# A change to a kernel

A Trainium2 kernel in raw Bass. Each change is traced through the code before it is run; then its result is given, and at the end why.

## The inputs

From the reference program:

~~~python
kernel_name = 'mk_gnn_resnorm_d2_gnn_r8_1b3ecb'
~~~

The reference program's inputs, by name, type and shape:

~~~text
x: float32 [6250, 256]
src: int32 [200000]
dst: int32 [200000]
edge_weight: float32 [200000]
node_vec: float32 [6250]
L0_gnn_gat_w: float32 [256, 256]
L0_gnn_gat_a_src: float32 [4, 64]
L0_gnn_gat_a_tgt: float32 [4, 64]
L0_gnn_gat_b: float32 [256]
L0_gnn_ln_local_g: float32 [256]
L0_gnn_ln_local_b: float32 [256]
L0_gnn_ln_global_g: float32 [256]
L0_gnn_ln_global_b: float32 [256]
L0_gnn_ln2_g: float32 [256]
L0_gnn_ln2_b: float32 [256]
L0_gnn_in_proj_w: float32 [512, 256]
L0_gnn_conv_w: float32 [256, 4]
L0_gnn_conv_b: float32 [256]
L0_gnn_x_proj_w: float32 [48, 256]
L0_gnn_dt_proj_w: float32 [256, 16]
L0_gnn_dt_proj_b: float32 [256]
L0_gnn_A_log: float32 [256, 16]
L0_gnn_D_param: float32 [256]
L0_gnn_out_proj_w: float32 [256, 256]
L0_gnn_wl: float32 [256, 256]
L0_gnn_wg: float32 [256, 256]
L0_gnn_ff1_w: float32 [512, 256]
L0_gnn_ff1_b: float32 [512]
L0_gnn_ff2_w: float32 [256, 512]
L0_gnn_ff2_b: float32 [256]
L1_gnn_W: float32 [256, 256]
L1_gnn_b: float32 [256]
L1_gnn_gamma: float32 [256]
L1_gnn_beta: float32 [256]
~~~

## The kernel

This version passes the check below. Parts that the changes do not touch are left out, as marked.

~~~python
from contextlib import ExitStack
import concourse.bass as bass
from concourse import mybir
F32 = mybir.dt.float32
BF16 = mybir.dt.bfloat16
I32 = mybir.dt.int32
ALU = mybir.AluOpType
ACT = mybir.ActivationFunctionType
AX = mybir.AxisListType
N, E, D = 6250, 200000, 256
HEADS, HD = 4, 64
TP = 125
TILES = N // TP
KB = 8
EDGES_SB = KB * TP
NSB = E // EDGES_SB
W = 48
NA = N + W + 6
ROW = D + HEADS
DSTATE, DCONV, DTR = 16, 4, 16
CH = 500
CT = CH // TP
NCH = -(-N // CH)
NP = NCH * CH
HI, LO = 98, 64
NHIST = HI * LO
SPLITS = 3
EPS = 1e-5
NEG = -3.0e38
class Link:
    def __init__(self, eng, sem):
        self.eng, self.sem, self.n = eng, sem, 0
# ... lines 33 to 36 left out
    def restart(self):
        self.eng.sem_clear(self.sem)
        self.n = 0
# ... lines 40 to 42 left out
    def sb(self, name, shape, dt=F32):
        return self.stack.enter_context(self.nc.sbuf_tensor(self.prefix + name, shape, dt))
    def ps(self, name, shape, dt=F32):
        return self.stack.enter_context(self.nc.psum_tensor(self.prefix + name, shape, dt))
    def sem(self, name):
        self.sems.append(self.nc.alloc_semaphore(self.prefix + name))
        return self.sems[-1]
# ... lines 50 to 52 left out
def rsqrt(v, link, out, value, half, square):
    MAGIC, STEPS = float(0x5F3759DF), 3
    link(v.tensor_scalar(out.bitcast(I32), value.bitcast(I32), 1, None, ALU.logical_shift_right))
    v.tensor_scalar(half, value, -0.5, None, ALU.mult)
    link(v.tensor_scalar(out.bitcast(I32), out.bitcast(I32), -1.0, MAGIC, ALU.mult, ALU.add))
    for _ in range(STEPS):
        link(v.tensor_tensor(square, out, out, ALU.mult))
        link(v.tensor_tensor(square, square, half, ALU.mult))
        link(v.scalar_tensor_tensor(out, square, 1.5, out, ALU.add, ALU.mult))
def tables_block(nc, A, S, K):
    G = 5
    GN = G * TP
    HC = 16
    HSTEPS = E // TP // HC
    with ExitStack() as stack:
        M = Parts(nc, stack, "tab_")
# ... lines 69 to 95 left out
        const_in, weights_in, dst_in, src_in = (M.sem(n) for n in ("const_in", "weights_in", "dst_in", "src_in"))
# ... lines 97 to 104 left out
        link_v, pad_ready, pad_out = M.sem("link_v"), M.sem("pad_ready"), M.sem("pad_out")
# ... lines 106 to 121 left out
                def step(i, last):
                    for par in range(2):
                        sp.wait_ge(proj_copied, i * (2 * G) + (par + 1) * G)
                        sp.dma_start(rows_dram[bass.ds(i * 2 + par, 1)].rearrange("a p j c -> (a p) j c"),
                                     rows[:, par, :, 0:ROW]).then_inc(rows_out[par], 16)
                        sp.wait_ge(rows_maxed, i * 2 + par + 1)
                        sp.dma_start(scores_dram[bass.ds(i * 2 + par, 1)].rearrange("a p j c -> (a p) j c"),
                                     split[:, par].rearrange("p j s h -> p j (s h)")).then_inc(scores_out[par], 16)
                        if not last:
                            sp.dma_start(xt[:, par], xT[:, :, bass.ds((i * 2 + par + 2) * GN, GN)]).then_inc(xt_in[par], 16)
# ... lines 132 to 163 left out
                def step(i, first):
                    for par in range(2):
                        pe.wait_ge(xt_in[par], (i + 1) * 16)
                        for j in range(G):
                            if not (first and par == 0):
                                pe.wait_ge(proj_copied, i * (2 * G) + (par - 1) * G + j + 1)
                            for k in range(2):
                                last = nc.tensor.matmul(psr[j][:, :], xt[:, par, k, j * TP:(j + 1) * TP], waug[:, k],
                                                        start=(k == 0), stop=(k == 1))
                            last.then_inc(proj_done, 1)
# ... lines 174 to 194 left out
                def step(i, first):
                    for par in range(2):
                        if not first:
                            act.wait_ge(rows_out[par], i * 16)
                            act.wait_ge(scores_out[par], i * 16)
                            act.wait_ge(rows_maxed, i * 2 + par - 1)
                        for j in range(G):
                            act.wait_ge(proj_done, i * (2 * G) + par * G + j + 1)
                            act.copy(rows[:, par, j], psr[j][:, :]).then_inc(proj_copied, 1)
# ... lines 204 to 261 left out
def ranks_block(nc, A, S, K):
    PADT = (NP - N) // TP
    with ExitStack() as stack:
        M = Parts(nc, stack, "rank_")
# ... lines 266 to 268 left out
        x_in, z_ready, z_out, rank_ready, scattered, link_v = (
            M.sem(n) for n in ("x_in", "z_ready", "z_out", "rank_ready", "scattered", "link_v"))
# ... lines 271 to 292 left out
def mamba_block(nc, A, S, K):
    ODD = [1.0 / 13, 1.0 / 11, 1.0 / 9, 1.0 / 7, 1.0 / 5, 1.0 / 3]
    with ExitStack() as stack:
        M = Parts(nc, stack, "mam_")
# ... lines 297 to 319 left out
        pos = M.sb("pos", [128, 2, CH])
# ... lines 321 to 335 left out
        params_in, x_in, x_turned, xT_ready = (M.sem(n) for n in ("params_in", "x_in", "x_turned", "xT_ready"))
# ... lines 337 to 342 left out
        y_ready, out_done, out_copied, stored = (M.sem(n) for n in ("y_ready", "out_done", "out_copied", "stored"))
        a_ready, history, init_ready, link_v, link_a = (M.sem(n) for n in ("a_ready", "history", "init_ready", "link_v", "link_a"))
        with nc.Block() as block:
            @block.sync
            def _(sp):
# ... lines 348 to 353 left out
                ys = S.ys.rearrange("(c j p) f -> c p j f", j=CT, p=TP)
                sp.dma_start(xr[:, :, :], xs[0]).then_inc(x_in, 16)
                def step(c, last):
                    if not last:
                        sp.wait_ge(x_turned, c + 1)
                        sp.dma_start(xr[:, :, :], xs[bass.ds(c + 1, 1)].rearrange("a p j f -> (a p) j f")).then_inc(x_in, 16)
                    sp.wait_ge(out_copied, (c + 1) * CT)
                    sp.dma_start(ys[bass.ds(c, 1)].rearrange("a p j f -> (a p) j f"), yrows[:, :, :]).then_inc(stored, 16)
# ... lines 362 to 534 left out
def edge_pass(nc, A, S, K, weighted):
# ... lines 536 to 543 left out
    with ExitStack() as stack:
        M = Parts(nc, stack, "gat_" if weighted else "gcn_")
# ... lines 546 to 554 left out
        psT = [M.ps(f"psT{i}", [128, 512]) for i in range(2)]
        if weighted:
# ... lines 557 to 568 left out
            emax = M.sb("emax", [TP, KB, HEADS])
# ... lines 570 to 589 left out
        link_v, ticks, credited = M.sem("link_v"), M.sem("ticks"), M.sem("credited")
        key_parts_in, key_ready, key_out, keys_in, col_done, col_copied = (
            M.sem(n) for n in ("key_parts_in", "key_ready", "key_out", "keys_in", "col_done", "col_copied"))
        rows_used = weighed if weighted else summed
        def in_rounds(eng, before, step, after):
            turns = eng.value_load(K.rounds[0:1, 0:1], min_val=1, max_val=-(-N // W))
# ... lines 596 to 607 left out
        def hold(eng, sem, value):
            eng.wait_ge(sem, value)
            eng.sem_inc(ticks, 1)
        with nc.Block() as block:
            @block.sync
            def _(sp):
                if weighted:
                    sp.dma_start(degrow[:, :], S.deg[0:N].rearrange("(t p) -> t p", p=TP)).then_inc(key_parts_in, 16)
                    sp.dma_start(noise[:, :], A.node_vec.rearrange("(t p) -> t p", p=TP)).then_inc(key_parts_in, 16)
                    sp.dma_start(tri[:, :], A.tri).then_inc(key_parts_in, 16)
# ... lines 618 to 625 left out
                def step(m, q, u):
                    s = q * 4 + u
                    n = m * 4 + u
                    hold(sp, summed, DONE(n - 4))
                    sp.dma_start(src[:, u], A.src_cols[bass.ds(s, 1)].rearrange("a p k -> (a p) k")).then_inc(src_in[u], 16)
                    sp.dma_start(dst[:, u], A.dst_cols[bass.ds(s, 1)].rearrange("a p k -> (a p) k")).then_inc(dst_in[u], 16)
                    if weighted:
                        hold(sp, b_done, DONE(n - 2))
                        at = sp.value_load(base_i[0:1, bass.ds(s, 1)], min_val=0, max_val=N)
                        sp.dma_start(dstrow[:, u % 2], A.dst[bass.ds(s * EDGES_SB, EDGES_SB)].partition_broadcast(W)
                                     ).then_inc(dstrow_in[u % 2], 16)
                        sp.dma_start(tscore[:, u % 2], S.stgt[bass.ds(at, W), :]).then_inc(tscore_in[u % 2], 16)
                in_rounds(sp, before, step, nothing)
                if weighted:
                    sp.wait_ge(emax_ready, 1)
                    sp.dma_start(S.emax.rearrange("(p a) -> p a", a=1), emax1[:, :]).then_inc(emax_out, 16)
                    sp.wait_ge(emax_out, 16)
                    sp.dma_start(emaxall[:, :], S.emax.partition_broadcast(TP)).then_inc(emax_in, 16)
            @block.gpsimd
            def _(pool):
                pool.wait_ge(credited, 1)
                def step(m, q, u):
                    s = q * 4 + u
                    hold(pool, src_in[u], (m + 1) * 16)
                    hold(pool, rows_used, DONE(m * 4 + u - 4))
                    for k in range(KB):
                        pool.indirect_dma_start(rows[:, u, k, :], None, table,
                                                bass.IndirectOffsetOnAxis(ap=src[:, u, k:k + 1], axis=0)).then_inc(rows_in[u], 16)
                in_rounds(pool, nothing, step, nothing)
            @block.tensor
            def _(pe):
                if weighted:
                    pe.wait_ge(key_ready, 1)
                    nc.tensor.transpose(psT[0][0:TP, 0:TILES], keyrow[:, :],
                                        K.ident[0:TILES, 0:TILES]).then_inc(col_done, 1)
# ... lines 661 to 699 left out
            def _(act):
                if weighted:
                    act.wait_ge(col_done, 1)
                    act.copy(keycol[:, :], psT[0][0:TP, 0:TILES]).then_inc(col_copied, 1)
                act.wait_ge(credited, 1)
                def copy_sums(n, u):
                    act.wait_ge(summed, DONE(n))
                    act.wait_ge(turned, DONE(n - 2))
                    act.copy(part[:, u % 2], psA[u % 2][:, 0:cols]).then_inc(copied, 1)
                def step(m, q, u):
                    n = m * 4 + u
                    if weighted:
                        act.wait_ge(scored, DONE(n))
                        act.wait_ge(summed, DONE(n - 2))
                        act.activation(wrows[:, u % 2, :, D:ROW], expo[:, u % 2], ACT.Exp).then_inc(w_ready, 1)
                    if not (isinstance(q, int) and q == 0 and u == 0):
                        copy_sums(n - 1, (u - 1) % 4)
# ... lines 717 to 720 left out
            def _(v):
# ... lines 722 to 767 left out
                def scores(m, s, u):
# ... lines 769 to 779 left out
                    v.tensor_tensor(expo[:, u % 2], score[:, :, :], bound[:, :, :], ALU.subtract).then_inc(scored, 1)
                    link(v.tensor_tensor(masked[:, :, :], score[:, :, :], outside[:, u].unsqueeze(2).to_broadcast([TP, KB, HEADS]), ALU.add))
                    link(v.tensor_tensor(emax[:, :, :], emax[:, :, :], masked[:, :, :], ALU.max))
                def window(s):
                    return v.value_load(base_i[0:1, bass.ds(s, 1)], min_val=0, max_val=N)
                def add_sums(m, u, at):
                    n = m * 4 + u
                    hold(v, turned, DONE(n))
                    there = K.sums[:, :, bass.ds(at, W)]
                    if weighted:
                        v.tensor_tensor(K.den[:, bass.ds(at, W)], K.den[:, bass.ds(at, W)], psT[u % 2][0:HEADS + 1, 2 * W:3 * W], ALU.add)
                    v.tensor_tensor(there, there, psT[u % 2][:, 0:2 * W].rearrange("p (k w) -> p k w", k=2), ALU.add).then_inc(added, 1)
                    hold(v, added, DONE(n))
                def weigh(m, s, u):
                    v.wait_ge(w_ready, DONE(m * 4 + u))
                    v.tensor_tensor(wrows[:, u % 2, :, 0:D].rearrange("p k (h f) -> p k h f", h=HEADS),
                                    rows[:, u, :, 0:D].rearrange("p k (h f) -> p k h f", h=HEADS),
                                    wrows[:, u % 2, :, D:ROW].unsqueeze(3).to_broadcast([TP, KB, HEADS, HD]), ALU.mult).then_inc(weighed, 1)
                def before(r):
                    link.restart()
                    select(r * QUADS, 0, 0)
                    select(r * QUADS, 1, 1)
                    if weighted:
                        hold(v, keys_in, (r + 1) * 16)
                def step(m, q, u):
                    s = q * 4 + u
                    known = isinstance(s, int)
                    if u == 0:
                        link.restart()
                    if weighted:
                        scores(m, s, u)
                    if not (known and s >= NSB - 2):
                        select(m + (u + 2) // 4, s + 2, (u + 2) % 4)
                    if weighted:
                        weigh(m, s, u)
                    at = None if known and s == 0 else window(s - 1)
                    if weighted:
                        rank_piece(q, u)
                    if at is not None:
                        add_sums(m - (1 if u == 0 else 0), (u - 1) % 4, at)
                    if known and s == NSB - 1:
                        add_sums(m, u, window(s))
                def after(r):
                    link.restart()
                    link(v.tensor_scalar(base[:, :], base[:, :], float(W), float(N), ALU.add, ALU.min))
                    v.tensor_copy(base_i[:, :], base[0:1, :]).then_inc(base_ready, 1)
                in_rounds(v, before, step, after)
                if weighted:
                    link.restart()
                    v.tensor_reduce(emax1[:, :], emax[:, :, :], axis=AX.XY, op=ALU.max).then_inc(emax_ready, 1)
                    v.wait_ge(emax_in, 16)
                    link(v.tensor_reduce(K.emax[:, :], emaxall[:, :], axis=AX.X, op=ALU.max))
        M.close()
def nodes_block(nc, A, S, K):
# ... lines 834 to 839 stand in the diff
        ff1 = M.sb("ff1", [128, 2, 2 * D])
# ... lines 841 to 867 stand in the diff
        var, rstd, half, square = (M.sb(n, [TP, G]) for n in ("var", "rstd", "half", "square"))
        psR = M.ps("psR", [TP, G, 512])
        psT = M.ps("psT", [128, 2, 512])
# ... lines 871 to 892 stand in the diff
                for t, a in ((wgate[:, 0:2], A.wlT), (wgate[:, 2:4], A.wgT), (ff1[:, :, :], A.ff1_wT), (ff2[:, :, :], A.ff2_wT)):
# ... lines 894 to 997 stand in the diff
                v.wait_ge(weights_in, 96)
                def vec(n):
                    return vecs[:, n].unsqueeze(1).to_broadcast([TP, G, D])
                def layer_norm(out, t, gain=None, shift=None, signal=None):
                    for j in range(G):
                        last = v.bn_stats(stats[:, j], t[:, j])
                    link(last)
                    for j in range(G):
                        last = v.bn_aggr(mv[:, j], stats[:, j])
                    link(last)
                    link(v.tensor_scalar(var[:, :], mv[:, :, 1], EPS, None, ALU.add))
                    rsqrt(v, link, rstd[:, :], var[:, :], half[:, :], square[:, :])
                    for j in range(G):
# ... lines 1011 to 1063 stand in the diff
    CHUNKS = N // CN
    with ExitStack() as stack:
        M = Parts(nc, stack, "out_")
        w = M.sb("w", [128, 2, D])
        vec = M.sb("vec", [128, 3, 2])
        dinv = M.sb("dinv", [128, N])
        g = M.sb("g", [128, 2, CN])
        o = M.sb("o", [128, 2, N])
        stats = M.sb("stats", [128, 2, CHUNKS, 6])
        mv = M.sb("mv", [128, 2, 2])
        gain = M.sb("gain", [128, 2])
        shift = M.sb("shift", [128, 2])
        act_o = M.sb("act_o", [128, 2, CN])
        x1 = M.sb("x1", [TP, 2, D])
        res = M.sb("res", [TP, 2, D])
        stat1 = M.sb("stat1", [TP, 2, 6])
        mv1 = M.sb("mv1", [TP, 2, 2])
        y = M.sb("y", [TP, 2, D])
        var, half, square = (M.sb(n, [128, 2]) for n in ("var", "half", "square"))
        rstd = M.sb("rstd", [TP, 2])
        psO = M.ps("psO", [128, 2, 512])
        psT = M.ps("psT", [TP, 2, 512])
        weights_in, dinv_in, g_ready, o_done, scaled, o_ready = (M.sem(n) for n in ("weights_in", "dinv_in", "g_ready", "o_done", "scaled", "o_ready"))
        norm_ready, relu_ready, turned, x1_in, y_ready, stored = (M.sem(n) for n in ("norm_ready", "relu_ready", "turned", "x1_in", "y_ready", "stored"))
        stat_ready, link_v, link_a, ticks = (M.sem(n) for n in ("stat_ready", "link_v", "link_a", "ticks"))
        def hold(eng, sem, value):
            eng.wait_ge(sem, value)
            eng.sem_inc(ticks, 1)
        def chunks(eng, step):
            step(0, True)
            with eng.Fori(1, CHUNKS) as c:
                step(c, False)
        def by_chunk(dram, c):
            return dram.rearrange("(g j p) c -> g p j c", j=2, p=TP)[bass.ds(c, 1)].rearrange("a p j c -> (a p) j c")
        with nc.Block() as block:
            @block.sync
            def _(sp):
                sp.dma_start(w[:, :, :], A.gcn_w.rearrange("(k p) n -> p k n", p=128)).then_inc(weights_in, 16)
                sp.dma_start(vec[:, :, :], A.colvecs).then_inc(weights_in, 16)
                sp.dma_start(dinv[:, :], S.dinv.partition_broadcast(128)).then_inc(dinv_in, 16)
                def step(c, first):
                    if not first:
                        hold(sp, y_ready, c)
                    sp.dma_start(x1[:, :, :], by_chunk(S.x1, c)).then_inc(x1_in, 16)
                    hold(sp, y_ready, c + 1)
                    sp.dma_start(by_chunk(out, c), y[:, :, :]).then_inc(stored, 16)
                chunks(sp, step)
                sp.wait_ge(stored, 16 * CHUNKS)
            @block.tensor
            def _(pe):
                pe.wait_ge(weights_in, 32)
                def product(c, first):
                    if not first:
# ... lines 1117 to 1122 left out
                def turn(c, first):
                    hold(pe, relu_ready, c + 1)
                    if not first:
                        hold(pe, y_ready, c)
                    for j in range(2):
                        for k in range(2):
                            last = nc.tensor.transpose(psT[:, j, k * 128:(k + 1) * 128], act_o[:, k, j * TP:(j + 1) * TP], K.ident[:, :])
                    last.then_inc(turned, 1)
# ... lines 1131 to 1133 left out
            def _(act):
                def bias(c, first):
# ... lines 1136 to 1139 left out
                def relu(c, first):
# ... lines 1141 to 1144 left out
                    last.then_inc(relu_ready, 1)
                act.wait_ge(weights_in, 32)
# ... lines 1147 to 1150 left out
            def _(v):
                link = Link(v, link_v)
                v.wait_ge(dinv_in, 16)
                def scale(c, first):
                    v.wait_ge(o_done, c + 1)
                    v.tensor_tensor(o[:, :, bass.ds(c * CN, CN)], psO[:, :, 0:CN],
                                    dinv[:, bass.ds(c * CN, CN)].unsqueeze(1).to_broadcast([128, 2, CN]), ALU.mult).then_inc(scaled, 1)
# ... lines 1158 to 1170 left out
                v.tensor_tensor(shift[:, :], vec[:, 2], shift[:, :], ALU.subtract).then_inc(norm_ready, 1)
                link.restart()
                def last_norm(c, first):
# ... lines 1174 to 1185 left out
                    if not first:
                        v.wait_ge(stored, c * 16)
# ... lines 1188 to 1192 left out
def build(nc, A, out):
    S, K = Named(), Named()
    S.proj = nc.dram_tensor("proj_rows", (N, ROW), F32).ap()
    S.stgt = nc.dram_tensor("target_scores", (NA, SPLITS * HEADS), BF16).ap()
    S.smax = nc.dram_tensor("source_maxima", (TP * HEADS,), F32).ap()
    S.low = nc.dram_tensor("window_lows", (NSB,), F32).ap()
    S.span = nc.dram_tensor("superblock_widths", (NSB,), F32).ap()
    S.deg = nc.dram_tensor("out_degrees", (NHIST,), F32).ap()
    S.key = nc.dram_tensor("keys", (N,), F32).ap()
    S.rank = nc.dram_tensor("ranks", (N,), I32).ap()
    S.xs = nc.dram_tensor("ordered_rows", (NP, D), F32).ap()
    S.ys = nc.dram_tensor("mamba_rows", (NP, D), F32).ap()
    S.x1 = nc.dram_tensor("x1_rows", (N, D), F32).ap()
    S.x1d = nc.dram_tensor("x1_scaled_rows", (N, D), F32).ap()
    S.dinv = nc.dram_tensor("degree_scales", (N,), F32).ap()
    S.emax = nc.dram_tensor("score_maxima", (TP,), F32).ap()
    with ExitStack() as stack:
        P = Parts(nc, stack, "")
        K.ident = P.sb("ident", [128, 128])
        K.iota = P.sb("iota", [128, 128])
        K.pidx = P.sb("pidx", [128, 1])
        K.steps = P.sb("steps", [1, 132])
        K.low = P.sb("low", [128, NSB])
        K.smax = P.sb("smax", [TP, HEADS])
        K.rounds = P.sb("rounds", [1, 1], I32)
        K.rank = P.sb("rank", [TP, TILES], I32)
        K.smaller = P.sb("smaller", [TP, 4 * TILES])
        K.ties = P.sb("ties", [TP, TILES])
        K.sums = P.sb("sums", [128, 2, NA])
        K.den = P.sb("den", [HEADS + 1, NA])
        K.emax = P.sb("emax", [TP, 1])
# ... lines 1224 to 1232 left out
def layout(inputs):
# ... lines 1234 to 1241 left out
    halves = lambda a: np.ascontiguousarray(a.reshape(2, 128, -1).transpose(1, 0, 2))
# ... lines 1243 to 1273 left out
~~~

## The check

Each version is built for the chip and then run in the instruction-level simulator with its race detector on. The run must end, and the outputs must be finite and agree with the reference within bounds. A version can fail by a data race, a semaphore race, a deadlock, NaN or inf, wrong values, a read of memory that it has not written, or a refusal by the build. The simulator fills memory that was never written with NaN and refuses most reads of bytes that still belong to an earlier tile. The race detector takes semaphore waits and drains, with what follows from them, as order. Queue order serves between TensorE's matmuls and transposes, except in the row-tile case below; on another engine it does not order a compute instruction's write after an earlier compute instruction's read, whatever the distance. It also counts as data races, when nothing orders them, two engines on one PSUM bank and 32-partition quadrant, reads included; two matmuls from different row tiles of one tiling mode into one bank and quadrant; and two Pool instructions in which different Q7 cores both read or both write the same 16 partitions, the cores being counted from each operand's start partition. A wait on an engine's compute instruction covers its earlier compute instructions. Most reads of SBUF or PSUM bytes last written under another tensor's name are refused, padding included.

## Change 1, to the kernel above

~~~diff
--- before.py
+++ after.py
@@ -834,6 +834,9 @@
     G = 2
     GN = G * TP
     GROUPS = N // GN
+    ENTER, MIX, FEED, LEAVE = range(4)
+    TURNS = GROUPS + LEAVE
+    assert TURNS % 4 == 0
     with ExitStack() as stack:
         M = Parts(nc, stack, "node_")
         wgate = M.sb("wgate", [128, 4, D])
@@ -841,27 +844,27 @@
         ff2 = M.sb("ff2", [128, 4, D])
         ff1_b = M.sb("ff1_b", [128, 4])
         vecs = M.sb("vecs", [TP, 8, D])
-        x = M.sb("x", [TP, G, D])
-        ym = M.sb("ym", [TP, G, D])
-        tsc = M.sb("tsc", [TP, G, SPLITS, HEADS], BF16)
-        rank = M.sb("rank", [TP, G], I32)
+        x = M.sb("x", [TP, 4, G, D])
+        ym = M.sb("ym", [TP, 2, G, D])
+        tsc = M.sb("tsc", [TP, 2, G, SPLITS, HEADS], BF16)
+        rank = M.sb("rank", [TP, 2, G], I32)
         sumsT = M.sb("sumsT", [128, 2, GN])
         denT = M.sb("denT", [HEADS + 1, GN])
         eps_e = M.sb("eps_e", [TP, G, HEADS])
         den = M.sb("den", [TP, G, HEADS])
-        count = M.sb("count", [TP, G])
-        dinv = M.sb("dinv", [TP, G])
+        dinv = M.sb("dinv", [TP, 4, G])
         pre = M.sb("pre", [TP, G, D])
         low = M.sb("low", [TP, G, D])
         pos = M.sb("pos", [TP, G, D])
-        hl = M.sb("hl", [TP, G, D])
-        ha = M.sb("ha", [TP, G, D])
+        hl = M.sb("hl", [TP, 2, G, D])
+        ha = M.sb("ha", [TP, 2, G, D])
         gate = M.sb("gate", [TP, G, D])
-        h = M.sb("h", [TP, G, D])
+        h = M.sb("h", [TP, 2, G, D])
         f = M.sb("f", [TP, G, D])
-        x1 = M.sb("x1", [TP, G, D])
-        x1d = M.sb("x1d", [TP, G, D])
-        hT = M.sb("hT", [128, 4, GN])
+        x1 = M.sb("x1", [TP, 2, G, D])
+        x1d = M.sb("x1d", [TP, 2, G, D])
+        gT = M.sb("gT", [128, 4, GN])
+        hT = M.sb("hT", [128, 2, GN])
         rT = M.sb("rT", [128, 4, GN])
         stats = M.sb("stats", [TP, G, 6])
         mv = M.sb("mv", [TP, G, 2])
@@ -871,22 +874,36 @@
         psG = M.ps("psG", [TP, G, 512])
         psF = M.ps("psF", [128, 2, 512])
         GAT_B, LL_G, LL_B, LG_G, LG_B, L2_G, L2_B, FF2_B = range(8)
-        weights_in, x_in, rank_ready, ym_in = (M.sem(n) for n in ("weights_in", "x_in", "rank_ready", "ym_in"))
-        slices_ready, rows_turned, bound_ready, eps_ready = (M.sem(n) for n in ("slices_ready", "rows_turned", "bound_ready", "eps_ready"))
-        pre_ready, elu_ready, normed, hT_done, hT_ready = (M.sem(n) for n in ("pre_ready", "elu_ready", "normed", "hT_done", "hT_ready"))
+        weights_in, rank_ready = (M.sem(n) for n in ("weights_in", "rank_ready"))
+        stored = [M.sem(f"stored{i}") for i in range(2)]
+        x_in = [M.sem(f"x_in{i}") for i in range(4)]
+        tsc_in = [M.sem(f"tsc_in{i}") for i in range(2)]
+        ym_in = [M.sem(f"ym_in{i}") for i in range(2)]
+        slices_ready, rows_turned, bound_ready, eps_ready, rows_used = (
+            M.sem(n) for n in ("slices_ready", "rows_turned", "bound_ready", "eps_ready", "rows_used"))
+        pre_ready, elu_ready, normed, g_turned, g_copied = (M.sem(n) for n in ("pre_ready", "elu_ready", "normed", "g_turned", "g_copied"))
         gate_done, gate_ready, h_ready, h_turned, h_copied = (M.sem(n) for n in ("gate_done", "gate_ready", "h_ready", "h_turned", "h_copied"))
-        ff1_done, relu_ready, ff2_done, x1_ready, x1_turned, x1_copied = (M.sem(n) for n in (
-            "ff1_done", "relu_ready", "ff2_done", "x1_ready", "x1_turned", "x1_copied"))
-        stored, link_v, link_a, ticks, sums_taken = (M.sem(n) for n in ("stored", "link_v", "link_a", "ticks", "sums_taken"))
+        ff1_done, relu_ready, ff2_done, ff2_used, x1_ready, x1_turned, x1_copied = (M.sem(n) for n in (
+            "ff1_done", "relu_ready", "ff2_done", "ff2_used", "x1_ready", "x1_turned", "x1_copied"))
+        link_v, link_a, ticks = (M.sem(n) for n in ("link_v", "link_a", "ticks"))
         def hold(eng, sem, value):
             eng.wait_ge(sem, value)
             eng.sem_inc(ticks, 1)
-        def groups(eng, step):
-            step(0, True)
-            with eng.Fori(1, GROUPS) as g:
-                step(g, False)
-        def by_group(dram):
-            return dram.rearrange("(g j p) c -> g p j c", j=G, p=TP)
+        def turns(eng, turn):
+            def run(i, u):
+                known = isinstance(i, int)
+                turn(i, u, lambda lag: not known or 0 <= i - lag < GROUPS)
+            for u in range(4):
+                run(u, u)
+            with eng.Fori(1, TURNS // 4 - 1) as q:
+                for u in range(4):
+                    run(q * 4 + u, u)
+            for u in range(4):
+                run(TURNS - 4 + u, u)
+        def by_group(dram, g):
+            return dram.rearrange("(g j p) c -> g p j c", j=G, p=TP)[bass.ds(g, 1)].rearrange("a p j c -> (a p) j c")
+        def later(i, n):
+            return not isinstance(i, int) or i >= n
         with nc.Block() as block:
             @block.sync
             def _(sp):
@@ -894,104 +911,155 @@
                     sp.dma_start(t, a.rearrange("(k p) n -> p k n", p=128)).then_inc(weights_in, 16)
                 sp.dma_start(ff1_b[:, :], A.ff1_b).then_inc(weights_in, 16)
                 sp.dma_start(vecs[:, :, :], A.rowvecs.partition_broadcast(TP)).then_inc(weights_in, 16)
-                def step(g, first):
-                    if not first:
-                        hold(sp, x1_ready, g)
-                    sp.dma_start(x[:, :, :], by_group(A.x)[bass.ds(g, 1)].rearrange("a p j c -> (a p) j c")).then_inc(x_in, 16)
-                    sp.dma_start(tsc[:, :, :, :].rearrange("p j s h -> p j (s h)"), by_group(S.stgt[0:N])[bass.ds(g, 1)].rearrange("a p j c -> (a p) j c")).then_inc(x_in, 16)
-                    hold(sp, x1_ready, g + 1)
-                    sp.dma_start(by_group(S.x1)[bass.ds(g, 1)].rearrange("a p j c -> (a p) j c"), x1[:, :, :]).then_inc(stored, 16)
-                    sp.dma_start(by_group(S.x1d)[bass.ds(g, 1)].rearrange("a p j c -> (a p) j c"), x1d[:, :, :]).then_inc(stored, 16)
-                    with nc.allow_non_contiguous_dma(reason="one value a node"):
-                        sp.dma_start(by_group(S.dinv.rearrange("(n c) -> n c", c=1))[bass.ds(g, 1)].rearrange("a p j c -> (a p) j c"),
-                                     dinv[:, :].unsqueeze(2)).then_inc(stored, 16)
-                groups(sp, step)
-                sp.wait_ge(stored, 48 * GROUPS)
+                def load(g, u):
+                    sp.dma_start(x[:, u], by_group(A.x, g)).then_inc(x_in[u], 16)
+                    sp.dma_start(tsc[:, u % 2].rearrange("p j s h -> p j (s h)"), by_group(S.stgt[0:N], g)).then_inc(tsc_in[u % 2], 16)
+                load(0, 0)
+                def turn(i, u, on):
+                    if on(ENTER) and not (isinstance(i, int) and i + 1 >= GROUPS):
+                        if later(i, 1):
+                            hold(sp, bound_ready, i)
+                        if later(i, 3):
+                            hold(sp, x1_ready, i - 2)
+                        load(i + 1, (u + 1) % 4)
+                    if on(FEED):
+                        g = i - FEED
+                        hold(sp, x1_ready, g + 1)
+                        sp.dma_start(by_group(S.x1, g), x1[:, u % 2]).then_inc(stored[(u - FEED) % 2], 16)
+                        sp.dma_start(by_group(S.x1d, g), x1d[:, u % 2]).then_inc(stored[(u - FEED) % 2], 16)
+                        with nc.allow_non_contiguous_dma(reason="one value a node"):
+                            sp.dma_start(by_group(S.dinv.rearrange("(n c) -> n c", c=1), g),
+                                         dinv[:, (u - FEED) % 4].unsqueeze(2)).then_inc(stored[(u - FEED) % 2], 16)
+                turns(sp, turn)
+                sp.wait_ge(stored[0], 48 * ((GROUPS + 1) // 2))
+                sp.wait_ge(stored[1], 48 * (GROUPS // 2))
             @block.gpsimd
             def _(pool):
-                def step(g, first):
-                    if not first:
-                        hold(pool, x1_ready, g)
-                    pool.tensor_copy(rank[:, :], K.rank[:, bass.ds(g * G, G)]).then_inc(rank_ready, 1)
-                    hold(pool, rank_ready, g + 1)
-                    for j in range(G):
-                        pool.indirect_dma_start(ym[:, j, :], None, S.ys, bass.IndirectOffsetOnAxis(ap=rank[:, j:j + 1], axis=0)).then_inc(ym_in, 16)
-                groups(pool, step)
+                def turn(i, u, on):
+                    if on(ENTER):
+                        if later(i, 2):
+                            hold(pool, rows_used, i - 1)
+                        pool.tensor_copy(rank[:, u % 2], K.rank[:, bass.ds(i * G, G)]).then_inc(rank_ready, 1)
+                        hold(pool, rank_ready, i + 1)
+                        for j in range(G):
+                            pool.indirect_dma_start(ym[:, u % 2, j, :], None, S.ys,
+                                                    bass.IndirectOffsetOnAxis(ap=rank[:, u % 2, j:j + 1], axis=0)).then_inc(ym_in[u % 2], 16)
+                turns(pool, turn)
             @block.tensor
             def _(pe):
                 pe.wait_ge(weights_in, 96)
-                def step(g, first):
-                    hold(pe, slices_ready, g + 1)
-                    if not first:
-                        pe.wait_ge(x1_copied, g)
-                    for j in range(G):
-                        for half in range(2):
-                            nc.tensor.transpose(psR[:, j, half * 128:(half + 1) * 128], sumsT[:, half, j * TP:(j + 1) * TP], K.ident[:, :])
-                        last = nc.tensor.transpose(psR[:, j, D:D + HEADS + 1], denT[:, j * TP:(j + 1) * TP], K.ident[0:HEADS + 1, 0:HEADS + 1])
-                    last.then_inc(rows_turned, 1)
-                    hold(pe, normed, g + 1)
-                    for j in range(G):
-                        for k in range(4):
-                            row = (hl, ha)[k // 2][:, j, (k % 2) * 128:(k % 2 + 1) * 128]
-                            last = nc.tensor.transpose(psT[:, k // 2, (k % 2) * GN + j * TP:(k % 2) * GN + (j + 1) * TP], row, K.ident[0:TP, 0:TP])
-                    last.then_inc(hT_done, 1)
-                    hold(pe, hT_ready, g + 1)
-                    for j in range(G):
-                        for k in range(4):
-                            last = nc.tensor.matmul(psG[:, j, 0:D], hT[:, k, j * TP:(j + 1) * TP], wgate[:, k], start=(k == 0), stop=(k == 3))
-                    last.then_inc(gate_done, 1)
-                    hold(pe, h_ready, g + 1)
-                    for j in range(G):
-                        for k in range(2):
-                            last = nc.tensor.transpose(psT[:, 0, k * GN + j * TP:k * GN + (j + 1) * TP], h[:, j, k * 128:(k + 1) * 128], K.ident[0:TP, 0:TP])
-                    last.then_inc(h_turned, 1)
-                    hold(pe, h_copied, g + 1)
-                    for m in range(4):
-                        for k in range(2):
-                            last = nc.tensor.matmul(psF[:, m // 2, (m % 2) * GN:(m % 2 + 1) * GN], ff1[:, k, m * 128:(m + 1) * 128], hT[:, k],
-                                                    start=(k == 0), stop=(k == 1))
-                    last.then_inc(ff1_done, 1)
-                    hold(pe, relu_ready, g + 1)
-                    for j in range(G):
-                        for k in range(4):
-                            last = nc.tensor.matmul(psG[:, j, 0:D], rT[:, k, j * TP:(j + 1) * TP], ff2[:, k], start=(k == 0), stop=(k == 3))
-                    last.then_inc(ff2_done, 1)
-                    hold(pe, x1_ready, g + 1)
-                    for j in range(G):
-                        for k in range(2):
-                            last = nc.tensor.transpose(psT[:, 0, k * GN + j * TP:k * GN + (j + 1) * TP], x1d[:, j, k * 128:(k + 1) * 128], K.ident[0:TP, 0:TP])
-                    last.then_inc(x1_turned, 1)
-                groups(pe, step)
+                small = K.ident[0:TP, 0:TP]
+                def turn(i, u, on):
+                    if on(ENTER):
+                        hold(pe, slices_ready, i + 1)
+                        if later(i, 1):
+                            hold(pe, rows_used, i)
+                        for j in range(G):
+                            for k in range(2):
+                                nc.tensor.transpose(psR[:, j, k * 128:(k + 1) * 128], sumsT[:, k, j * TP:(j + 1) * TP], K.ident[:, :])
+                            last = nc.tensor.transpose(psR[:, j, D:D + HEADS + 1], denT[:, j * TP:(j + 1) * TP], K.ident[0:HEADS + 1, 0:HEADS + 1])
+                        last.then_inc(rows_turned, 1)
+                    if on(MIX):
+                        s = (u - MIX) % 2
+                        hold(pe, normed, i - MIX + 1)
+                        if later(i, LEAVE + 1):
+                            hold(pe, x1_copied, i - LEAVE)
+                        for j in range(G):
+                            for k in range(4):
+                                row = (hl, ha)[k // 2][:, s, j, (k % 2) * 128:(k % 2 + 1) * 128]
+                                last = nc.tensor.transpose(psT[:, k // 2, (k % 2) * GN + j * TP:(k % 2) * GN + (j + 1) * TP], row, small)
+                        last.then_inc(g_turned, 1)
+                        hold(pe, g_copied, i - MIX + 1)
+                        if later(i, FEED + 1):
+                            hold(pe, ff2_used, i - FEED)
+                        for j in range(G):
+                            for k in range(4):
+                                last = nc.tensor.matmul(psG[:, j, 0:D], gT[:, k, j * TP:(j + 1) * TP], wgate[:, k], start=(k == 0), stop=(k == 3))
+                        last.then_inc(gate_done, 1)
+                    if on(FEED):
+                        g = i - FEED
+                        s = (u - FEED) % 2
+                        hold(pe, h_ready, g + 1)
+                        for j in range(G):
+                            for k in range(2):
+                                last = nc.tensor.transpose(psT[:, 0, k * GN + j * TP:k * GN + (j + 1) * TP], h[:, s, j, k * 128:(k + 1) * 128], small)
+                        last.then_inc(h_turned, 1)
+                        hold(pe, h_copied, g + 1)
+                        for m in range(4):
+                            for k in range(2):
+                                last = nc.tensor.matmul(psF[:, m // 2, (m % 2) * GN:(m % 2 + 1) * GN], ff1[:, k, m * 128:(m + 1) * 128], hT[:, k],
+                                                        start=(k == 0), stop=(k == 1))
+                        last.then_inc(ff1_done, 1)
+                        hold(pe, relu_ready, g + 1)
+                        if on(MIX):
+                            hold(pe, gate_ready, i - MIX + 1)
+                        else:
+                            hold(pe, ff2_used, g)
+                        for j in range(G):
+                            for k in range(4):
+                                last = nc.tensor.matmul(psG[:, j, 0:D], rT[:, k, j * TP:(j + 1) * TP], ff2[:, k], start=(k == 0), stop=(k == 3))
+                        last.then_inc(ff2_done, 1)
+                    if on(LEAVE):
+                        g = i - LEAVE
+                        s = (u - LEAVE) % 2
+                        hold(pe, x1_ready, g + 1)
+                        if on(FEED):
+                            hold(pe, h_copied, i - FEED + 1)
+                        if not on(MIX):
+                            hold(pe, x1_copied, g)
+                        for j in range(G):
+                            for k in range(2):
+                                last = nc.tensor.transpose(psT[:, 1, k * GN + j * TP:k * GN + (j + 1) * TP], x1d[:, s, j, k * 128:(k + 1) * 128], small)
+                        last.then_inc(x1_turned, 1)
+                turns(pe, turn)
             @block.scalar
             def _(act):
                 link = Link(act, link_a)
                 halves = lambda t: t.rearrange("p (k n) -> p k n", k=2)
                 act.wait_ge(weights_in, 96)
-                def step(g, first):
-                    link.restart()
+                def slices(g, first):
+                    if not first:
+                        hold(act, rows_turned, g)
                     act.copy(sumsT[:, :, :], K.sums[:, :, bass.ds(g * GN, GN)])
                     act.copy(denT[:, :], K.den[:, bass.ds(g * GN, GN)]).then_inc(slices_ready, 1)
-                    act.wait_ge(bound_ready, g + 1)
-                    act.activation(eps_e[:, :, :], den[:, :, :], ACT.Exp, scale=-1.0, bias=K.emax[:, 0:1]).then_inc(eps_ready, 1)
-                    act.wait_ge(pre_ready, g + 1)
-                    act.activation(pos[:, :, :], pre[:, :, :], ACT.Relu)
-                    act.activation(low[:, :, :], low[:, :, :], ACT.Exp).then_inc(elu_ready, 1)
-                    act.wait_ge(hT_done, g + 1)
-                    for kk in range(2):
-                        last = act.copy(hT[:, 2 * kk:2 * kk + 2], halves(psT[:, kk, 0:2 * GN]))
-                    last.then_inc(hT_ready, 1)
-                    act.wait_ge(gate_done, g + 1)
-                    link(act.activation(gate[:, :, :], psG[:, :, 0:D], ACT.Exp, scale=-1.0))
-                    act.activation(gate[:, :, :], gate[:, :, :], ACT.Copy, bias=1.0).then_inc(gate_ready, 1)
-                    act.wait_ge(h_turned, g + 1)
-                    act.copy(hT[:, 0:2], halves(psT[:, 0, 0:2 * GN])).then_inc(h_copied, 1)
-                    act.wait_ge(ff1_done, g + 1)
-                    for m in range(4):
-                        last = act.activation(rT[:, m], psF[:, m // 2, (m % 2) * GN:(m % 2 + 1) * GN], ACT.Relu, bias=ff1_b[:, m:m + 1])
-                    last.then_inc(relu_ready, 1)
-                    hold(act, x1_turned, g + 1)
-                    act.copy(K.sums[:, :, bass.ds(g * GN, GN)], halves(psT[:, 0, 0:2 * GN])).then_inc(x1_copied, 1)
-                groups(act, step)
+                slices(0, True)
+                def turn(i, u, on):
+                    if u == 0:
+                        link.restart()
+                    if on(MIX):
+                        g = i - MIX
+                        act.wait_ge(g_turned, g + 1)
+                        for k in range(2):
+                            last = act.copy(gT[:, 2 * k:2 * k + 2], halves(psT[:, k, 0:2 * GN]))
+                        last.then_inc(g_copied, 1)
+                    if on(ENTER):
+                        act.wait_ge(bound_ready, i + 1)
+                        act.activation(eps_e[:, :, :], den[:, :, :], ACT.Exp, scale=-1.0, bias=K.emax[:, 0:1]).then_inc(eps_ready, 1)
+                        if not (isinstance(i, int) and i + 1 >= GROUPS):
+                            slices(i + 1, False)
+                    if on(MIX):
+                        g = i - MIX
+                        act.wait_ge(gate_done, g + 1)
+                        if later(i, 2):
+                            act.wait_ge(h_ready, g)
+                        act.activation(gate[:, :, :], psG[:, :, 0:D], ACT.Tanh, scale=0.5).then_inc(gate_ready, 1)
+                    if on(ENTER):
+                        act.wait_ge(pre_ready, i + 1)
+                        act.activation(pos[:, :, :], pre[:, :, :], ACT.Relu)
+                        act.activation(low[:, :, :], low[:, :, :], ACT.Exp).then_inc(elu_ready, 1)
+                    if on(FEED):
+                        g = i - FEED
+                        act.wait_ge(h_turned, g + 1)
+                        act.copy(hT[:, :, :], halves(psT[:, 0, 0:2 * GN])).then_inc(h_copied, 1)
+                        act.wait_ge(ff1_done, g + 1)
+                        for m in range(4):
+                            last = act.activation(rT[:, m], psF[:, m // 2, (m % 2) * GN:(m % 2 + 1) * GN], ACT.Relu, bias=ff1_b[:, m:m + 1])
+                        last.then_inc(relu_ready, 1)
+                    if on(LEAVE):
+                        g = i - LEAVE
+                        hold(act, x1_turned, g + 1)
+                        act.copy(K.sums[:, :, bass.ds(g * GN, GN)], halves(psT[:, 1, 0:2 * GN])).then_inc(x1_copied, 1)
+                turns(act, turn)
             @block.vector
             def _(v):
                 link = Link(v, link_v)
@@ -1011,53 +1079,70 @@
                         last = v.tensor_scalar(out[:, j], t[:, j], mv[:, j, 0:1], rstd[:, j:j + 1], ALU.subtract, ALU.mult)
                     link(last)
                     if gain is not None:
-                        link(v.tensor_tensor(out[:, :, :], out[:, :, :], vec(gain), ALU.mult))
-                        last = v.tensor_tensor(out[:, :, :], out[:, :, :], vec(shift), ALU.add)
+                        link(v.tensor_tensor(out, out, vec(gain), ALU.mult))
+                        last = v.tensor_tensor(out, out, vec(shift), ALU.add)
                         last.then_inc(signal, 1) if signal is not None else link(last)
-                def step(g, first):
-                    link.restart()
-                    v.wait_ge(x_in, (g + 1) * 32)
-                    link(v.tensor_reduce(den[:, :, :], tsc[:, :, :, :].rearrange("p j s h -> p j h s"), axis=AX.X, op=ALU.add))
-                    link(v.tensor_tensor(den[:, :, :], den[:, :, :], K.smax[:, :].unsqueeze(1).to_broadcast([TP, G, HEADS]), ALU.add))
-                    v.scalar_tensor_tensor(den[:, :, :], den[:, :, :], 0.2, den[:, :, :], ALU.mult, ALU.max).then_inc(bound_ready, 1)
-                    v.wait_ge(ym_in, (g + 1) * 16 * G)
-                    link(v.tensor_tensor(ha[:, :, :], x[:, :, :], ym[:, :, :], ALU.add))
-                    layer_norm(ha, ha, LG_G, LG_B)
-                    v.wait_ge(rows_turned, g + 1)
-                    v.wait_ge(eps_ready, g + 1)
-                    if not first:
-                        v.wait_ge(stored, g * 48)
-                    link(v.scalar_tensor_tensor(den[:, :, :], eps_e[:, :, :], 1e-16, psR[:, :, D:D + HEADS], ALU.mult, ALU.add))
-                    link(v.tensor_scalar(var[:, :], psR[:, :, D + HEADS], 1.0, None, ALU.add))
-                    rsqrt(v, link, dinv[:, :], var[:, :], half[:, :], square[:, :])
-                    link(v.tensor_scalar(den[:, :, :], den[:, :, :], 1e-37, None, ALU.max))
-                    link(v.reciprocal(den[:, :, :], den[:, :, :]))
-                    link(v.tensor_tensor(pre[:, :, :].rearrange("p j (h f) -> p j h f", h=HEADS),
-                                         psR[:, :, 0:D].rearrange("p j (h f) -> p j h f", h=HEADS),
-                                         den[:, :, :].unsqueeze(3).to_broadcast([TP, G, HEADS, HD]), ALU.mult))
-                    link(v.tensor_tensor(pre[:, :, :], pre[:, :, :], x[:, :, :], ALU.add))
-                    link(v.tensor_tensor(pre[:, :, :], pre[:, :, :], vec(GAT_B), ALU.add))
-                    v.tensor_scalar(low[:, :, :], pre[:, :, :], 0.0, None, ALU.min).then_inc(pre_ready, 1)
-                    v.wait_ge(elu_ready, g + 1)
-                    link(v.scalar_tensor_tensor(hl[:, :, :], low[:, :, :], -1.0, pos[:, :, :], ALU.add, ALU.add))
-                    layer_norm(hl, hl, LL_G, LL_B, normed)
-                    v.wait_ge(normed, g + 1)
-                    link(v.tensor_tensor(h[:, :, :], hl[:, :, :], ha[:, :, :], ALU.subtract))
-                    v.wait_ge(gate_ready, g + 1)
-                    link(v.reciprocal(gate[:, :, :], gate[:, :, :]))
-                    link(v.tensor_tensor(h[:, :, :], h[:, :, :], gate[:, :, :], ALU.mult))
-                    v.tensor_tensor(h[:, :, :], h[:, :, :], ha[:, :, :], ALU.add).then_inc(h_ready, 1)
-                    v.wait_ge(h_ready, g + 1)
-                    link(v.tensor_tensor(x1[:, :, :], h[:, :, :], vec(FF2_B), ALU.add))
-                    v.wait_ge(ff2_done, g + 1)
-                    link(v.tensor_tensor(f[:, :, :], x1[:, :, :], psG[:, :, 0:D], ALU.add))
-                    layer_norm(f, f, L2_G, L2_B)
-                    link(v.tensor_tensor(f[:, :, :], f[:, :, :], x[:, :, :], ALU.add))
-                    layer_norm(x1, f)
-                    for j in range(G):
-                        last = v.tensor_scalar(x1d[:, j], x1[:, j], dinv[:, j:j + 1], None, ALU.mult)
-                    last.then_inc(x1_ready, 1)
-                groups(v, step)
+                def turn(i, u, on):
+                    if u == 0:
+                        link.restart()
+                    if on(ENTER):
+                        xg, hag, hlg = x[:, u], ha[:, u % 2], hl[:, u % 2]
+                        hold(v, x_in[u], (i - u + 4) * 4)
+                        hold(v, tsc_in[u % 2], (i - u % 2 + 2) * 8)
+                        if later(i, 2):
+                            hold(v, g_turned, i - 1)
+                        link(v.tensor_reduce(den[:, :, :], tsc[:, u % 2].rearrange("p j s h -> p j h s"), axis=AX.X, op=ALU.add))
+                        link(v.tensor_tensor(den[:, :, :], den[:, :, :], K.smax[:, :].unsqueeze(1).to_broadcast([TP, G, HEADS]), ALU.add))
+                        v.scalar_tensor_tensor(den[:, :, :], den[:, :, :], 0.2, den[:, :, :], ALU.mult, ALU.max).then_inc(bound_ready, 1)
+                        v.wait_ge(ym_in[u % 2], (i - u % 2 + 2) * 8 * G)
+                        link(v.tensor_tensor(hag, xg, ym[:, u % 2], ALU.add))
+                        layer_norm(hag, hag, LG_G, LG_B)
+                        hold(v, rows_turned, i + 1)
+                        hold(v, eps_ready, i + 1)
+                        if later(i, 4):
+                            hold(v, stored[u % 2], (i - u % 2 - 2) * 24)
+                        link(v.scalar_tensor_tensor(den[:, :, :], eps_e[:, :, :], 1e-16, psR[:, :, D:D + HEADS], ALU.mult, ALU.add))
+                        link(v.tensor_scalar(var[:, :], psR[:, :, D + HEADS], 1.0, None, ALU.add))
+                        rsqrt(v, link, dinv[:, u], var[:, :], half[:, :], square[:, :])
+                        link(v.tensor_scalar(den[:, :, :], den[:, :, :], 1e-37, None, ALU.max))
+                        link(v.reciprocal(den[:, :, :], den[:, :, :]))
+                        v.tensor_tensor(pre[:, :, :].rearrange("p j (h f) -> p j h f", h=HEADS),
+                                        psR[:, :, 0:D].rearrange("p j (h f) -> p j h f", h=HEADS),
+                                        den[:, :, :].unsqueeze(3).to_broadcast([TP, G, HEADS, HD]), ALU.mult).then_inc(rows_used, 1)
+                        hold(v, rows_used, i + 1)
+                        link(v.tensor_tensor(pre[:, :, :], pre[:, :, :], xg, ALU.add))
+                        link(v.tensor_tensor(pre[:, :, :], pre[:, :, :], vec(GAT_B), ALU.add))
+                        v.tensor_scalar(low[:, :, :], pre[:, :, :], 0.0, None, ALU.min).then_inc(pre_ready, 1)
+                    if on(MIX):
+                        s = (u - MIX) % 2
+                        if later(i, MIX + 2):
+                            hold(v, h_turned, i - MIX - 1)
+                        link(v.tensor_tensor(h[:, s], hl[:, s], ha[:, s], ALU.subtract))
+                        hold(v, gate_ready, i - MIX + 1)
+                        link(v.scalar_tensor_tensor(h[:, s], gate[:, :, :], 1.0, h[:, s], ALU.add, ALU.mult))
+                        v.scalar_tensor_tensor(h[:, s], h[:, s], 0.5, ha[:, s], ALU.mult, ALU.add).then_inc(h_ready, 1)
+                    if on(ENTER):
+                        hold(v, elu_ready, i + 1)
+                        link(v.scalar_tensor_tensor(hlg, low[:, :, :], -1.0, pos[:, :, :], ALU.add, ALU.add))
+                        layer_norm(hlg, hlg, LL_G, LL_B, normed)
+                    if on(FEED):
+                        g = i - FEED
+                        s = (u - FEED) % 2
+                        if later(i, FEED + 2):
+                            hold(v, stored[s], (g - s) * 24)
+                            hold(v, x1_turned, g - 1)
+                        hold(v, h_ready, g + 1)
+                        link(v.tensor_tensor(f[:, :, :], h[:, s], vec(FF2_B), ALU.add))
+                        hold(v, ff2_done, g + 1)
+                        v.tensor_tensor(f[:, :, :], f[:, :, :], psG[:, :, 0:D], ALU.add).then_inc(ff2_used, 1)
+                        hold(v, ff2_used, g + 1)
+                        layer_norm(f[:, :, :], f[:, :, :], L2_G, L2_B)
+                        link(v.tensor_tensor(f[:, :, :], f[:, :, :], x[:, (u - FEED) % 4], ALU.add))
+                        layer_norm(x1[:, s], f[:, :, :])
+                        for j in range(G):
+                            last = v.tensor_scalar(x1d[:, s, j], x1[:, s, j], dinv[:, (u - FEED) % 4, j:j + 1], None, ALU.mult)
+                        last.then_inc(x1_ready, 1)
+                turns(v, turn)
         M.close()
 def output_block(nc, A, S, K, out):
     CN = 2 * TP
~~~

### Trace

1. The hunks, in order.
 - Constants: ENTER, MIX, FEED, LEAVE = 0..3. GROUPS = 6250/250 = 25 and TURNS = 28, so the assert holds.
 - Buffers: x and dinv get 4 slots. ym, tsc, rank, hl, ha, h, x1, x1d get 2. hT splits into gT (4 planes) and hT (2 planes); count goes.
 - Semaphores: x_in by 4, tsc_in, ym_in and stored by 2; new rows_used, g_turned, g_copied, ff2_used; sums_taken goes.
 - `turns`: 4 static turns, a `Fori(1, 6)` of 4 turns each, 4 static turns.
 - SP: load one group ahead, store two turns late.
 - Pool: gather by slot.
 - PE: four stages over psR, psT, psG, psF; x1d's transposes move to psT bank 1.
 - Act: stages interleaved; Exp plus add becomes Tanh.
 - Vector: `layer_norm` takes APs; stages interleaved; the gate becomes 0.5·(1+tanh).

2. Loop ranges. Static turns are 0..3, q = 1..5 gives 4..23, and the tail gives 24..27. In the Fori `on` is always true: 4−3 = 1 ≥ 0 and 23 < 25, so that is right. At 24 all stages run, at 25 MIX to LEAVE, at 26 FEED and LEAVE, at 27 LEAVE (group 24). SP's load stops at 24 and reaches group 24 from turn 23. The K.sums index ends at 24·250+250 = 6250, inside 6304.

3. Space. x adds 6 KiB, ym 2, the five pairs hl, ha, h, x1, x1d 10, and gT/hT 2000 bytes. The node block is then near 77 KB a partition. The printed K tensors are near 79 KB, of which sums is 50432 and den 25216. That is about 156 KB against the 208 KiB usable by the Trainium skill (SBUF). The left-out persistent lines could add some, but the gap is over 50 KB. PSUM stays at 8 banks.

4. DMA counts. `hold(v, x_in[u], (i - u + 4) * 4)`: i = 0 gives 16, i = 5 gives 32, i = 24 gives 112 = 7·16 (groups 0, 4, .., 24). `tsc_in` at i = 5: (5−1+2)·8 = 48 for groups 1, 3, 5. `ym_in` at i = 5: 6·16 = 96, three groups of 32. `stored[u % 2]` at i = 4: 2·24 = 48, group 0 only. In FEED at i = 4, (2−0)·24 = 48, the same. The end waits are 48·13 and 48·12, right for 25 groups.

5. Can increments of a later group meet those waits? The Trainium skill (DMA) warns of two transfers in flight on one semaphore. tsc of group i+2 is issued after `bound_ready` i+1, which vector raises after its wait for group i. x of group i+4 follows `x1_ready` i+1. ym of i+2 follows `rows_used` i+1, raised after the ym wait. Store of i−2 follows `x1_ready` i−1, which is raised after the vector's waits for the store of i−4. Transfers of one group share a full count, which names them all. No semaphore race.

6. Slots refilled by DMA. x of i+1 replaces i−3, last read in FEED at turn i−1; `hold(sp, x1_ready, i - 2)` covers it. tsc of i+1 replaces i−1, closed by `bound_ready` ≥ i. At i = 1 that is 1. ym and rank of i replace i−2: `rows_used` ≥ i−1 comes after the ym add was linked and after the gather had landed, so the gather's read of rank is over too. Pool waits `rank_ready` before the gather reads rank.

7. sumsT, denT, psR. Act `slices(i+1)` waits `rows_turned` i+1, so PE has read group i. PE waits `slices_ready` i+1 and `rows_used` i before writing psR. `rows_used` sits on the last psR read, and the two earlier reads are linked. K.sums columns of group g are read by slices and written in LEAVE at turn g+3; act's wait on `rows_turned` lies between, so that same-engine write after read is ordered.

8. den, eps_e, pre, low, pos. The den reduce at turn i follows the previous `eps_ready` wait. Act writes eps_e after `bound_ready` i+1, past the linked read of the old eps_e. Vector writes pre after its `elu_ready` wait of the prior turn; act writes pos and low after `pre_ready`, which follows the linked hl read.

9. hl, ha, h. At turn i, ha slot i%2 last held i−2: PE's read is closed by `g_turned` ≥ i−1. Does vector's own unlinked read, `h[:, s], 0.5, ha[:, s]`, stand open? Later linked instructions on the vector queue complete first, and a wait on one covers earlier ones. hl's last add only raises `normed`; vector reads it next turn, after the linked den reduce. h slot of i−1 last held i−3: `h_turned` ≥ i−2 covers PE, and the FEED links cover vector.

10. psT. MIX at turn i writes both banks. Bank 0 was last copied under `h_copied`, which PE waited on in turn i−1; bank 1 under `x1_copied` ≥ i−3, which is group i−4 from turn i−1. FEED rewrites bank 0 after `g_copied` i. LEAVE rewrites bank 1, also after `g_copied`. With MIX off, turn 26 (g = 24−1 = 23) waits `x1_copied` 23, turn 27 waits 24: exactly the previous LEAVE. No read meets a write on one bank.

11. psG and psF. The gate of group i−1 waits `ff2_used` ≥ i−2, group i−3's read at turn i−1. ff2 waits `gate_ready` i, so act's Tanh read is over. At turn 26 it waits `ff2_used` 24, group 23. psF's reads ended at `relu_ready`, waited on before. gT, hT and rT are rewritten after `g_turned`, `h_turned` and `ff1_done`, each raised by a PE instruction later than the old reads.

12. gate. Act's Tanh for g = i−1 waits `h_ready` ≥ i−1, vector's last use of the old gate. The arithmetic is (tanh(z/2)+1)·(hl−ha)·0.5+ha, equal to the former sigmoid mix. Operands are SBUF, or one PSUM input, legal on these engines.

13. dinv, x1, x1d. dinv slot of i−4: its store is waited on before the rsqrt, and vector's read is two turns old with links between. x1 and x1d slots of g−2: `stored` as in step 4, plus `x1_turned` ≥ g−1, PE's LEAVE at turn i−1.

14. Is there a cycle? At turn i PE's ENTER and MIX need only turn i−1. Act's `g_turned`, `bound_ready`, `rows_turned` and `gate_done` follow. Vector reaches `pre_ready` needing rows_turned and eps_ready, then takes `gate_ready`, which act raises before waiting for `pre_ready`. Then come elu, h_turned, ff1, relu, ff2_done and x1_ready. SP loads i+1 at turn i before waiting for `x1_ready` of i−2, so vector's next ENTER is fed. The order is acyclic, also in the first and last turns.

15. `link.restart()` at u = 0 clears link_v; `Link`'s call body is left out, and it is taken to wait on each increment as its uses imply. link_a is cleared but nothing increments it any more.

16. No fault was found. The riskiest access is PE's bank-1 write in LEAVE, shared with gate transposes; it is closed by `hold(pe, g_copied, i - MIX + 1)`, or in the tail by `hold(pe, x1_copied, g)`. The forecast is a pass.

Verdict before the run: it passes the check (chance of passing: 87 in 100).

### Result

The version passed the check.

## Why change 1 passed

A near version failed with a semaphore race:

~~~text
SemaphoreRace: DVE (I-6211) waits for semaphore $102 node_stored >= 48, which can be met by SP (I-4149) (incremented it to 16), SP (I-4150) (incremented it to 32), SP (I-4151) (incremented it to 48) and also by SP (I-4160) (incremented it to 64), SP (I-4161) (incremented it to 80), SP (I-4162) (incremented it to 96): on hardware the wait may pass after either.
~~~

From that version to this one (the hunks that bear on the fault; 2 others are left out):

~~~diff
--- before.py
+++ after.py
@@ -875,5 +875,6 @@
         psF = M.ps("psF", [128, 2, 512])
         GAT_B, LL_G, LL_B, LG_G, LG_B, L2_G, L2_B, FF2_B = range(8)
-        weights_in, rank_ready, stored, dinv_ready = (M.sem(n) for n in ("weights_in", "rank_ready", "stored", "dinv_ready"))
+        weights_in, rank_ready = (M.sem(n) for n in ("weights_in", "rank_ready"))
+        stored = [M.sem(f"stored{i}") for i in range(2)]
         x_in = [M.sem(f"x_in{i}") for i in range(4)]
         tsc_in = [M.sem(f"tsc_in{i}") for i in range(2)]
@@ -925,11 +926,12 @@
                         g = i - FEED
                         hold(sp, x1_ready, g + 1)
-                        sp.dma_start(by_group(S.x1, g), x1[:, u % 2]).then_inc(stored, 16)
-                        sp.dma_start(by_group(S.x1d, g), x1d[:, u % 2]).then_inc(stored, 16)
+                        sp.dma_start(by_group(S.x1, g), x1[:, u % 2]).then_inc(stored[(u - FEED) % 2], 16)
+                        sp.dma_start(by_group(S.x1d, g), x1d[:, u % 2]).then_inc(stored[(u - FEED) % 2], 16)
                         with nc.allow_non_contiguous_dma(reason="one value a node"):
                             sp.dma_start(by_group(S.dinv.rearrange("(n c) -> n c", c=1), g),
-                                         dinv[:, (u - FEED) % 4].unsqueeze(2)).then_inc(stored, 16)
+                                         dinv[:, (u - FEED) % 4].unsqueeze(2)).then_inc(stored[(u - FEED) % 2], 16)
                 turns(sp, turn)
-                sp.wait_ge(stored, 48 * GROUPS)
+                sp.wait_ge(stored[0], 48 * ((GROUPS + 1) // 2))
+                sp.wait_ge(stored[1], 48 * (GROUPS // 2))
             @block.gpsimd
             def _(pool):
@@ -1095,5 +1101,5 @@
                         hold(v, eps_ready, i + 1)
                         if later(i, 4):
-                            hold(v, stored, (i - 3) * 48)
+                            hold(v, stored[u % 2], (i - u % 2 - 2) * 24)
                         link(v.scalar_tensor_tensor(den[:, :, :], eps_e[:, :, :], 1e-16, psR[:, :, D:D + HEADS], ALU.mult, ALU.add))
                         link(v.tensor_scalar(var[:, :], psR[:, :, D + HEADS], 1.0, None, ALU.add))
@@ -1124,5 +1130,5 @@
                         s = (u - FEED) % 2
                         if later(i, FEED + 2):
-                            hold(v, stored, (g - 1) * 48)
+                            hold(v, stored[s], (g - s) * 24)
                             hold(v, x1_turned, g - 1)
                         hold(v, h_ready, g + 1)
~~~

The near version broke at vector's wait for old stores. Vector at turn 4 rewrites dinv slot 0 and x1 slot 0, so group 0's stores must be done. Group 1's stores are already allowed: `x1_ready` 2 is raised at turn 3, and SP's last wait before them is `hold(sp, x1_ready, g + 1)`, with none on a store.

The near version put all stores on one `stored` and waited `(i - 3) * 48`, or `(g - 1) * 48` in FEED: both give 48 at turn 4. The message shows three SP increments to 48 and three more to 96, which, at three stores a group, are those of groups 0 and 1; "the wait may pass after either". Which of the two waits I-6211 is, the message does not say.

Here `stored[(u - FEED) % 2]` splits the count. At turn 4 `hold(v, stored[u % 2], (i - u % 2 - 2) * 24)` asks 48 on `stored[0]`, which only group 0 can have reached. Group 2's stores need `x1_ready` 3, raised after `hold(v, stored[s], (g - s) * 24)`, also 48. The end waits, 48·13 and 48·12, are full totals.

The deciding rule is in the message, and the Trainium skill (DMA) agrees: where a wait counts only the earlier of two in-flight transfers that share a semaphore, early completions of the later one can fill the count; one semaphore per slot, as here, prevents that. The chip was not run.

The trace in hindsight. The forecast was right. Steps 4 and 5 decided it: 48 on `stored[0]` at turn 4 is group 0 only, and the next store of that parity follows vector's waits. The recounts of step 3 (node block about 77 KB, printed K tensors about 79 KB) hold.

Step 14 is false in "PE's ENTER and MIX need only turn i−1": MIX's gate matmuls hold `g_copied` at i, raised by act in turn i. No cycle results, since that copy waits only for `g_turned`.

At least three reasons do not hold in the first or last turns, though the accesses are ordered there too. Step 7's wait on `rows_turned` never comes for group 24, because `slices` stops there; `hold(act, x1_turned, g + 1)` orders that write. Step 9's den reduce is absent at turn 25; the links of FEED in turn 24 order the read of hl. Step 10's `h_copied` and `x1_copied` do not yet apply to bank 0 at turn 2 and bank 1 at turns 2 and 3; the `g_copied` wait of the turn before closes those reads.

Step 16 ranks psT bank 1 as riskiest, while the near run broke at the stores. Step 15 assumed the left-out body of `Link`. The pass settles the space doubt over left-out persistent lines and the freedom from deadlock in the simulator.

To carry over. When a loop is pipelined so that a second group's DMAs can be issued before the wait for the first group's, count which groups' increments can have reached that semaphore, and give each buffer slot its own if a later group's can that are ordered neither after the wait nor after the increments it counts.
